# A change to a kernel

A Trainium2 kernel in raw Bass. Each change is traced through the code before it is run; then its result is given, and at the end why.

## The inputs

The reference program's inputs, by name, type and shape:

~~~text
x: float32 [16, 100, 256]
ctx_768: float32 [16, 361, 192]
mask_BxS2_bf1: bool [16, 361]
L0_attn_Wqkv: float32 [768, 256]
L0_attn_bqkv: float32 [768]
L0_attn_Wr: float32 [257, 16]
L0_attn_br: float32 [257]
L0_xattn_W_Q: float32 [256, 256]
L0_xattn_W_K: float32 [192, 256]
L0_xattn_W_V: float32 [192, 256]
L0_xattn_W_O: float32 [256, 256]
L0_xattn_ln_lat_g: float32 [256]
L0_xattn_ln_lat_b: float32 [256]
L0_xattn_ln_in_g: float32 [192]
L0_xattn_ln_in_b: float32 [192]
L0_ffn_U1: float32 [256, 64]
L0_ffn_V1: float32 [64, 1024]
L0_ffn_b1: float32 [1024]
L0_ffn_U2: float32 [1024, 64]
L0_ffn_V2: float32 [64, 256]
L0_ffn_b2: float32 [256]
L1_attn_qkv_w: float32 [768, 256]
L1_attn_qkv_b: float32 [768]
L1_attn_out_w: float32 [256, 256]
L1_attn_out_b: float32 [256]
L1_xattn_Wq: float32 [256, 256]
L1_xattn_Wk: float32 [192, 256]
L1_xattn_Wv: float32 [192, 256]
L1_xattn_Wo: float32 [256, 256]
L1_ffn_router_w: float32 [8, 256]
L1_ffn_router_b: float32 [8]
L1_ffn_w_up: float32 [8, 512, 256]
L1_ffn_w_down: float32 [8, 256, 512]
L1_ffn_shared_w_up: float32 [1, 512, 256]
L1_ffn_shared_w_down: float32 [1, 256, 512]
~~~

## The kernel

This version passes the check below. Parts that the changes do not touch are left out, as marked.

~~~python
from contextlib import ExitStack
import concourse.bass as bass
from concourse import mybir
from concourse.alu_op_type import AluOpType as ALU
ACT = mybir.ActivationFunctionType
AX = mybir.AxisListType.X
F32, BF16, U8 = mybir.dt.float32, mybir.dt.bfloat16, mybir.dt.uint8
F32R = mybir.dt.float32r
B, T, D = 16, 100, 256
S, DC = 361, 192
G = 4
GT = G * T
C = D // 128
CK = DC // 2
JT = [(0, 128), (128, 128), (256, S - 256)]
FF, RANK = 1024, 64
E, F = 8, 512
NE = E + 1
FC = F // 128
NR = 257
# ... lines 21 to 24 left out
PIECES = [0, 0, 1, 0, 2, 1]
WPIECES = [0, 1, 0, 2, 0, 1]
NSTACK = 16 * len(PIECES)
WSLOTS = 3
LAG = 3
# ... lines 30 to 39 stand in the diff
def nth(ring, phase, i):
    before = 0
    for name, uses in USES[ring].items():
        if name == phase:
            assert i < uses, (ring, phase, i)
            return before + i + 1
        before += uses
    raise KeyError(phase)
# ... lines 48 to 76 left out
class Self:
    heads, scale, hgs, keys, tiles, lead = 16, 0.25, 4, T, [(0, T)], 2
    def __init__(self, phase, relative, steps, last, then):
        self.p, self.relative, self.steps, self.last, self.then = phase, relative, steps, last, then
class Cross:
    keys, tiles, relative, last = S, JT, False, {}
    def __init__(self, phase, pre, heads, scale, masked, lead, steps):
        self.p, self.pre, self.heads, self.scale, self.masked = phase, pre, heads, scale, masked
        self.hgs, self.lead, self.steps = heads // 4, lead, steps
CROSS1 = Cross("C1", "P1", 8, float(32 ** -0.5), False, 1, C1_STEPS)
CROSS4 = Cross("C4", "P4", 16, 0.25, True, 2, C4_STEPS)
SELF0, SELF3 = Self("S0", True, S0_STEPS, S0_LAST, CROSS1), Self("S3", False, S3_STEPS, S3_LAST, CROSS4)
# ... lines 89 to 105 left out
def decoder(nc, a, out):
    with ExitStack() as ctx:
        def sb(name, shape, dt=F32):
            return ctx.enter_context(nc.sbuf_tensor(name, shape, dt))
# ... lines 110 to 113 left out
        def sem(name):
            return ctx.enter_context(nc.semaphore(name))
# ... lines 116 to 126 left out
        u2, v2 = sb("u2", [128, FF // 128, 128]), sb("v2", [128, D])
        b1c, one64 = sb("b1c", [128, FF // 128]), sb("one64", [128, 1])
        rw, rb = sb("rw", [128, C, E]), sb("rb", [T, E])
        rank8 = sb("rank8", [T, E])
        sele = sb("sele", [128, E, 128])
        ident = sb("ident", [128, 128])
        identb = sb("identb", [128, 128], BF16)
        mask16, mask32 = sb("mask16", [128, 8]), sb("mask32", [128, 4])
        negones = sb("negones", [T, 128], BF16)
        ones32 = sb("ones32", [128, 32])
        neghalf = sb("neghalf", [128, 4])
        alibi = sb("alibi", [T, 16, T], BF16)
# ... lines 139 to 150 left out
        qbdb = sb("qbdb", [128, 2, 16 * T + HALO], BF16)
# ... lines 152 to 154 left out
        oT = sb("oT", [128, 4, T])
        rec = sb("rec", [T, 16])
# ... lines 157 to 163 stand in the diff
        UNION = 51200
        union, union_r = sb_both("union", [128, UNION // 4])
# ... lines 166 to 183 left out
        vx = region(8672, 128, [2, 3, 512], F32)
        cT = region(20960, CK, [2, 2, S], F32)
        cx = region(26736, 128, [2, 3, DC], F32)
# ... lines 187 to 190 left out
        qtok = region(1600, 128, [GT], F32)
# ... lines 192 to 202 left out
        qp_dram = nc.dram_tensor("q_pieces", (3, D, GT), BF16).ap()
        banks = {r: [ctx.enter_context(nc.psum_tensor(f"{r}_{i}", [128, 512], F32)) for i in range(n)]
                 for r, n in DEPTH.items()}
        def bank(ring, n):
            return banks[ring][(n - 1) % DEPTH[ring]]
# ... lines 208 to 213 stand in the diff
            group_sems.append(s)
            return s
# ... lines 216 to 222 stand in the diff
        half_in = [gsem(f"half_in{i}") for i in range(2 * WSLOTS)]
        down_used = gsem("down_used")
        half_hi, half_lo = gsem("half_hi"), gsem("half_lo")
        x_hi, x_lo = gsem("x_hi"), gsem("x_lo")
        hid_hi_made = gsem("hid_hi_made")
        hid_lo_made = gsem("hid_lo_made")
        pieces_made = gsem("pieces_made")
        kTb_made = gsem("kTb_made")
        qbdb_made = gsem("qbdb_made")
        qbd_made = gsem("qbd_made")
        dshift_made = gsem("dshift_made")
        var_made = gsem("var_made")
        rstd_made = gsem("rstd_made")
        ln_done = gsem("ln_done")
        z_made = gsem("z_made")
        cz_made = gsem("cz_made")
        bias_made = gsem("bias_made")
# ... lines 240 to 254 stand in the diff
        s0_fills = [("content", 0), ("content", 1), ("content", 2), ("rows", 0), ("rows", 1)]
        for u in range(4 * G):
            s0_fills += [("content", u + 3)] if u + 3 < 4 * G else []
            s0_fills += [("rows", u + 2)] if u + 2 < 4 * G else []
        def pa_content(b, hg):
            return nth("pa", "S0", 7 + s0_fills.index(("content", 4 * b + hg)))
# ... lines 261 to 269 left out
        def wait_half_used(engine, k):
# ... lines 271 to 273 left out
            else:
                engine.wait_ge(full["pb"], nth("pb", "M5", e * FC + FC - 1))
        def half_parts(k):
            return wh_slots[k // 2 % WSLOTS][:, k % 2, :], experts_r[:, k // 2 % WSLOTS, k % 2 * 1024:(k % 2 + 1) * 1024]
        def kv_fill(L, b, ring, i):
            per = USES[ring][L.pre]
            if b == 0:
                return nth(ring, L.pre, i)
            return nth(ring, L.p, (2 if ring == "pk0" else 0) + (b - 1) * per + i)
# ... lines 283 to 298 stand in the diff
                for t, n in ((u1, "u1"), (v1, "v1"), (u2, "u2"), (v2, "v2"), (b1c, "b1c")):
                    act.dma_start(t[:], a[n]).then_inc(w_ffn, 16)
                act.dma_start(wqkv[3][:], a["wqkv3"]).then_inc(w_self3, 16)
                act.dma_start(bqk[3][:], a["bqk3"]).then_inc(w_self3, 16)
# ... lines 303 to 308 stand in the diff
                act.dma_start(colmask[0:S - 256, 2, :], a["maskT"][256:S, :]).then_inc(w_cross4, 16)
                act.dma_start(rowmask[:], a["mask"].rearrange("b s -> (b s)").partition_broadcast(T)).then_inc(w_cross4, 16)
# ... lines 311 to 314 left out
            def _(dve):
                nc.vector.memset(negones[:], -1.0).then_inc(made, 1)
                nc.vector.memset(ones32[:], 1.0).then_inc(made, 1)
# ... lines 318 to 324 stand in the diff
                pick = union[0:R, 300:303]
                hb = union[0:R, 400:400 + 130].bitcast(BF16)[:, 0:NR]
                mb = union[0:R, 600:600 + 130].bitcast(BF16)[:, 0:NR]
                lb = union[0:R, 800:800 + 130].bitcast(BF16)[:, 0:NR]
                r = union[0:R, 1000:1000 + NR]
                r2 = union[0:R, 1300:1300 + NR]
# ... lines 331 to 340 left out
                nc.vector.tensor_scalar(r, hb, pick[:, 0:1], None, ALU.mult).then_inc(made, 1)
                dve.wait_ge(made, 12)
                nc.vector.scalar_tensor_tensor(out=r2, in0=mb, scalar=pick[:, 1:2], in1=r, op0=ALU.mult, op1=ALU.add).then_inc(made, 1)
                dve.wait_ge(made, 13)
                nc.vector.scalar_tensor_tensor(out=wstack[:], in0=lb, scalar=pick[:, 2:3], in1=r2, op0=ALU.mult, op1=ALU.add).then_inc(made, 1)
                dve.wait_ge(made, 14)
        with nc.Fori(0, B // G, 1) as g:
# ... lines 348 to 354 stand in the diff
                    sync.dma_start(qp_dram.rearrange("s (c p) t -> p s c t", p=128), pieces[:]).then_inc(pieces_out, 16)
                    sync.wait_ge(pieces_out, 16)
                    for s, piece in enumerate(PIECES):
                        sync.dma_start(qstack[16 * s:16 * s + 16], qp_dram[piece].rearrange("(h d) t -> d h t", d=16)).then_inc(qstack_in, 16)
                    for b in range(G):
                        if b < 2:
                            sync.wait_ge(full["pa"], nth("pa", "S0", 6))
                        else:
                            sync.wait_ge(full["pk1"], kv_fill(CROSS1, b - 2, "pk1", 0))
                            sync.wait_ge(full["pk0"], kv_fill(CROSS1, b - 2, "pk0", 0))
# ... lines 365 to 370 stand in the diff
                        src = a["ctxT"][bass.ds(g * G + b, 1)].rearrange("a d s -> (a d) s")
                        sync.dma_start(cT[:, b % 2, :, :], src.rearrange("(k p) s -> p k s", p=CK)).then_inc(cT_in[b % 2], 16)
                    for k in range(2 * WSLOTS, 2 * NE):
                        wait_half_used(sync, k - 2 * WSLOTS)
                        sync.dma_start(half(k), a["experts"][k // 2][:, k % 2 * 1024:(k % 2 + 1) * 1024]).then_inc(half_in[k % (2 * WSLOTS)], 16)
# ... lines 376 to 382 stand in the diff
                    def claim(ring, n):
                        if n > DEPTH[ring]:
                            pe.wait_ge(done[ring], n - DEPTH[ring])
                        return bank(ring, n)
                    def transpose_x(ph, src, ready, counts):
                        for b in range(G):
                            pe.wait_ge(ready, counts[b])
                            for c, ring in enumerate(("pk0", "pk1")):
                                n = nth(ring, ph, 0)
                                p = claim(ring, n) if b == 0 else bank(ring, n)
                                last = nc.tensor.transpose(p[:, b * T:(b + 1) * T], src[:, b, c * 128:(c + 1) * 128], ident[0:T, 0:T])
                                if b == G - 1:
                                    last.then_inc(full[ring], 1)
                    def wait_xT(ph):
                        pe.wait_ge(done["pk0"], nth("pk0", ph, 0))
                        pe.wait_ge(done["pk1"], nth("pk1", ph, 0))
                    def project_T(ring, n, w, col):
# ... lines 400 to 402 left out
                        last.then_inc(full[ring], 1)
# ... lines 404 to 411 left out
                    def positions():
                        pe.wait_ge(qstack_in, 16 * len(PIECES))
                        pe.wait_ge(pool_step, 1)
                        for k in range(13):
                            ring = "pa" if k % 2 == 0 else "pb"
# ... lines 417 to 448 left out
                    def values(L, b, i):
                        wv_l = wv[1] if L is CROSS1 else wv[4]
                        n = kv_fill(L, b, "pk1", (1 if L is CROSS1 else 0) + i)
                        p = claim("pk1", n)
                        j0, J = JT[i]
                        for k in range(2):
                            last = mm(p[0:J, 0:D], cT[:, b % 2, k, j0:j0 + J], wv_l[:, k, :], start=(k == 0), stop=(k == 1))
                        last.then_inc(full["pk1"], 1)
                    def content(b, hg):
                        pe.wait_ge(qbd_made, QBD["S0"] + b + 1)
                        mm(claim("pa", pa_content(b, hg))[0:T, 0:4 * T], kT[:, hg // 2, b * T:(b + 1) * T], qbd[:, b % 2, hg * 4 * T:(hg + 1) * 4 * T],
                           start=True, stop=True).then_inc(full["pa"], 1)
                    def rows(L, b, hg):
                        s = b % 2
                        if L.relative:
                            pe.wait_ge(done["pa"], pa_content(b, hg))
                            p = claim("pa", pa_max(L, b, hg))
                            for h in range(4):
                                last = nc.tensor.transpose(p[0:T, h * T:(h + 1) * T], s0[:, s, 4 * hg + h, :], ident[0:T, 0:T])
# ... lines 468 to 474 stand in the diff
                            h = 4 * hg + u
                            last = mm(p[:, u * T:(u + 1) * T], qbdb[:, s, h * T:h * T + 128], kTb[:, h // 8, b * T:(b + 1) * T],
                                      start=False, stop=True, skip_group_check=True)
# ... lines 478 to 484 stand in the diff
                        s, d = b % 2, hg_of(L, b, hg)
                        if not L.relative:
                            pe.wait_ge(qbd_made, QBD[L.p] + b + 1)
                        j0, J = L.tiles[j]
                        p = claim("pb", pb_exp(L, b, hg, j))[0:J, 0:4 * T]
# ... lines 490 to 499 left out
                        mm(p, negones[:, 0:J], dshift[:, d % 4, :], start=False, stop=True).then_inc(full["pb"], 1)
# ... lines 501 to 528 left out
                    def epilogue(L, li, b, part):
                        per = 1 if L.relative else 3
# ... lines 531 to 567 left out
                    def attention(L, li):
                        if L.relative:
                            pe.wait_ge(done["pk0"], nth("pk0", "S0", 3))
# ... lines 571 to 586 left out
                        times_v(L, G - 1, L.hgs - 1)
                        for part in range(3):
# ... lines 589 to 599 stand in the diff
                    pe.wait_ge(w_cross1, 96)
                    attention(SELF0, 0)
                    transpose_x("X1", z, z_made, [b + 1 for b in range(G)])
                    wait_xT("X1")
# ... lines 604 to 610 left out
                    pe.wait_ge(done["pk0"], nth("pk0", "F2", 0))
                    NF = FF // 128
                    n_po = nth("po", "F2", 0)
                    for i in range(NF + LAG):
                        if i < NF:
                            n = nth("pb", "F2", i)
                            mm(claim("pb", n)[:, 0:GT], v1[:, i * 128:(i + 1) * 128], ptok, start=True, stop=True).then_inc(full["pb"], 1)
                        if i >= LAG:
                            f = i - LAG
                            if f == 0:
                                claim("po", n_po)
                            pe.wait_ge(done["pb"], nth("pb", "F2", f))
                            last = mm(bank("po", 1)[:, 0:GT], u2[:, f, :], hid[:, f, :], start=(f == 0), stop=(f == NF - 1))
# ... lines 624 to 632 stand in the diff
                    attention(SELF3, 3)
                    transpose_x("X4", x, ln_done, [LN["S3"] + b + 1 for b in range(G)])
                    wait_xT("X4")
                    for i in range(C):
                        project_T("pk0", nth("pk0", "C4", i), wq[4], 128 * i)
# ... lines 638 to 650 left out
                    for i in range(chunks + LAG):
# ... lines 652 to 661 left out
                        if i >= LAG:
# ... lines 663 to 669 left out
                            for k, (w, hs) in enumerate(steps):
                                for c in range(C):
                                    last = mm(yb[c][:, 0:GT], w[:, c * 128:(c + 1) * 128], hs, start=(u == 0 and k == 0), stop=(u == chunks - 1 and k == 2))
                                    if u == chunks - 1 and k == 2:
                                        last.then_inc(full["pa"], 1)
                            if f == FC - 1 and e + WSLOTS < NE:
                                last.then_inc(down_used, 1)
                        if i == FC:
# ... lines 678 to 682 left out
                            pe.wait_ge(done["pk0"], nth("pk0", "M5", 0))
                        if i % FC == 0 and 0 < i < chunks:
# ... lines 685 to 688 left out
                                pe.wait_ge(done["pk1"], nth("pk1", "X5", 0))
                            mm(bank("pk1", 1)[:, 0:GT], sele[:, e, :], ctop, start=True, stop=True).then_inc(full["pk1"], 1)
# ... lines 691 to 700 stand in the diff
                    def copy_xT(ph):
                        n = nth("pk0", ph, 0)
                        act.wait_ge(full["pk0"], n)
                        fn(xT[:, 0, :], bank("pk0", n)[:, 0:GT], ACT.Copy).then_inc(done["pk0"], 1)
                    def project_q(L):
                        for c in range(C):
                            n = nth("pk0", L.p, c)
                            act.wait_ge(full["pk0"], n)
                            fn(qT[:, c, :], bank("pk0", n)[:, 0:GT], ACT.Copy).then_inc(done["pk0"], 1)
                    def self_project(li, L):
                        for i in range(4):
                            n = nth("pk0", L.p, i)
                            act.wait_ge(full["pk0"], n)
                            dst = (qT if i < C else kT)[:, i % C, :]
                            fn(dst, bank("pk0", n)[:, 0:GT], ACT.Identity, bias=bqk[li][:, i:i + 1]).then_inc(done["pk0"], 1)
# ... lines 716 to 725 left out
                    def attention(L):
                        for u in range(G * L.hgs):
# ... lines 728 to 731 left out
                            for j, (j0, J) in enumerate(L.tiles):
                                n = pb_exp(L, b, hg, j)
                                act.wait_ge(full["pb"], n)
                                src, dst = bank("pb", n)[0:J, 0:4 * T], pT[0:J, d % 3, j, :]
# ... lines 736 to 758 left out
                    for k in range(1, 13, 2):
                        n = nth("pb", "S0", k // 2)
                        act.wait_ge(full["pb"], n)
                        fn(pos[:, :, 8 * k:8 * k + 8], bank("pb", n)[0:T, :].rearrange("p (i m) -> p m i", i=8), ACT.Copy).then_inc(done["pb"], 1)
# ... lines 763 to 766 left out
                    fn(xT[:, 0, :], bank("pk0", n)[:, 0:GT], ACT.Identity, bias=lat_gb[:, 2:3], scale=lat_gb[:, 0:1]).then_inc(done["pk0"], 1)
# ... lines 768 to 773 left out
                    fn(ptok, bank("pk0", n)[:, 0:GT], ACT.Copy).then_inc(done["pk0"], 1)
                    for i in range(FF // 128):
                        n = nth("pb", "F2", i)
                        act.wait_ge(full["pb"], n)
                        fn(hid[:, i, :], bank("pb", n)[:, 0:GT], ACT.Gelu_apprx_tanh, bias=b1c[:, i:i + 1]).then_inc(done["pb"], 1)
# ... lines 779 to 785 stand in the diff
                    project_q(CROSS4)
                    attention(CROSS4)
# ... lines 788 to 792 left out
                    for i in range(NE * FC + 1):
                        if i < NE * FC:
                            if i == FC + 1:
                                n = nth("pk0", "M5", 0)
                                act.wait_ge(full["pk0"], n)
                                fn(ctop[0:E, :], bank("pk0", n)[0:E, 0:GT], ACT.Copy).then_inc(done["pk0"], 1)
                            n = nth("pb", "M5", i)
                            act.wait_ge(full["pb"], n)
                            fn(hid[:, i % 4, :], bank("pb", n)[:, 0:GT], ACT.Silu).then_inc(done["pb"], 1)
                        if i > 0:
                            if i - 1 < FC:
                                act.wait_ge(done["pb"], nth("pb", "M5", i - 1))
# ... lines 805 to 812 left out
                def _(pool):
                    steps = [0]
                    def block_diagonal(L, b):
                        per = L.heads // C
                        m = mask16 if per == 8 else mask32
                        for c in range(C):
                            dst = qbd[:, b % 2, c * per * T:(c + 1) * per * T].rearrange("p (h t) -> p h t", h=per)
                            q = qT[:, c, b * T:(b + 1) * T].unsqueeze(1).broadcast_to([128, per, T])
                            ins = nc.gpsimd.tensor_tensor(dst, q, m[:].unsqueeze(2).broadcast_to([128, per, T]), ALU.mult)
                        ins.then_inc(qbd_made, 1)
                    def diagonal_shifts(L, b, hg):
# ... lines 824 to 828 left out
                        dst = dshift[:, d % 4, :].rearrange("p (h t) -> p h t", h=4)
# ... lines 830 to 837 left out
                    def inverse_std(what, b):
                        r = ASK[(what, b)]
                        P, n = (128, 3) if what == "cx" else (T, 1)
                        pool.wait_ge(var_made, r + 1)
                        nc.gpsimd.tensor_scalar(vare[0:P, r % 4, 0:n], mv[0:P, r % 4, 0:n, 1], EPS, None, ALU.add).then_inc(pool_step, 1)
                        steps[0] += 1
                        pool.wait_ge(pool_step, steps[0])
                        nc.gpsimd.tensor_tensor(rstd[0:P, r % 4, 0:n], vare[0:P, r % 4, 0:n], neghalf[0:P, 0:n], ALU.pow).then_inc(rstd_made, 1)
                    def attention(L):
                        ph = L.p
                        pool.wait_ge(done["pk0"], nth("pk0", ph, C - 1))
                        block_diagonal(L, 0)
                        for hg in range(L.lead):
                            diagonal_shifts(L, 0, hg)
                        if L.relative:
# ... lines 853 to 858 stand in the diff
                                inverse_std(ph, b - 1)
                            if u + L.lead < G * L.hgs:
                                diagonal_shifts(L, (u + L.lead) // L.hgs, (u + L.lead) % L.hgs)
                            if L is CROSS1 and hg == 0 and b + 2 < G:
                                inverse_std("cx", b + 2)
                            if L is CROSS1 and b > 0 and hg == L.hgs - 1:
                                inverse_std(ph, b - 1)
                            if L.relative and hg == 0 and b + 2 < G:
                                pool.wait_ge(full["pa"], pa_content(b, 3))
# ... lines 868 to 872 left out
                        if L is not SELF0:
                            inverse_std(ph, G - 1)
# ... lines 875 to 885 stand in the diff
                    attention(CROSS4)
                    for k in range(2 * NE):
# ... lines 888 to 892 left out
                def _(dve):
                    v = nc.vector
                    steps = [0]
                    def then(ins):
                        ins.then_inc(dve_step, 1)
                        steps[0] += 1
                        dve.wait_ge(dve_step, steps[0])
                    def copy_xT(ph):
                        n = nth("pk1", ph, 0)
                        dve.wait_ge(full["pk1"], n)
                        v.tensor_copy(xT[:, 1, :], bank("pk1", n)[:, 0:GT]).then_inc(done["pk1"], 1)
                    def moments(src, what, b):
                        r = ASK[(what, b)]
                        then(v.bn_stats(bn6[0:T, r % 4, :], src))
                        v.bn_aggr(mv[0:T, r % 4, 0, :], bn6[0:T, r % 4, :]).then_inc(var_made, 1)
                    def normalised(dst, src, what, b, signal):
# ... lines 909 to 921 stand in the diff
                            dve.wait_ge(full["pk1"], n)
                            v.tensor_tensor(v16[:, b, :, 0:16], bank("pk1", n)[0:T, 0:D].rearrange("p (h d) -> p h d", h=16),
                                            bv[li][:].rearrange("p (h d) -> p h d", h=16), ALU.add).then_inc(done["pk1"], 1)
                    def context_stats(b):
# ... lines 926 to 934 stand in the diff
                    def context_normalised(b):
                        s, r = b % 2, ASK[("cx", b)]
                        dve.wait_ge(rstd_made, r + 1)
                        for j, (j0, J) in enumerate(JT):
                            ins = v.tensor_scalar(cx[0:J, s, j, :], cx[0:J, s, j, :], mv[0:J, r % 4, j, 0:1], rstd[0:J, r % 4, j:j + 1], ALU.subtract, ALU.mult)
                            if j < 2:
                                then(ins)
                        ins.then_inc(cz_made, 1)
                    def turned(L, b):
                        n = kv_fill(L, b, "pk1", 0)
                        dve.wait_ge(full["pk1"], n)
                        v.tensor_scalar(cT[:, b % 2, 1, :], bank("pk1", n)[0:CK, 0:S], in_gb[:, 1:2], in_gb[:, 3:4], ALU.mult, ALU.add).then_inc(done["pk1"], 1)
                    def values(L, b, i):
                        s, (j0, J) = b % 2, JT[i]
                        n = kv_fill(L, b, "pk1", (1 if L is CROSS1 else 0) + i)
                        dve.wait_ge(full["pk1"], n)
                        src = bank("pk1", n)[0:J, 0:D]
# ... lines 952 to 957 stand in the diff
                        dve.wait_ge(done["pk0"], kv_fill(L, b, "pk0", USES["pk0"][L.pre] - 1))
                        v.tensor_copy(kxTb[:, b % 2, :, 0:S], kxT[:, b % 2, :, :]).then_inc(kTb_made, 1)
                    def mask_bias(b, batch):
                        row = rowmask[:, bass.ds(batch * S, S)]
                        v.tensor_scalar(rowbias[:, b % 2, :], row, 1.0, BIG, ALU.subtract, ALU.mult).then_inc(bias_made, 1)
                        for P, j0, j1 in ((128, 0, 2), (S - 256, 2, 3)):
                            col = colmask[0:P, j0:j1, bass.ds(batch, 1)].rearrange("p j a -> p (j a)")
                            v.tensor_scalar(colbias[0:P, b % 2, j0:j1], col, 1.0, BIG * CROSS4.scale, ALU.subtract, ALU.mult).then_inc(bias_made, 1)
# ... lines 966 to 978 stand in the diff
                        v.scalar_tensor_tensor(
                            out=s0[:, b % 2, 4 * hg:4 * hg + 4, :], in0=bank("pa", n)[0:T, 0:4 * T].rearrange("p (h t) -> p h t", h=4), scalar=SELF0.scale,
                            in1=pos.rearrange("p (h b) t -> p h b t", b=G)[:, 4 * hg:4 * hg + 4, b, :],
                            op0=ALU.mult, op1=ALU.add).then_inc(done["pa"], 1)
                    def wait_shift(L, b):
                        if b > 1:
                            dve.wait_ge(dshift_made, hg_of(L, b - 2, L.hgs - 1) + 1)
                    def row_maxima(L, b, hg):
# ... lines 987 to 989 left out
                        dve.wait_ge(full["pa"], n)
                        v.tensor_reduce(shift[:, b % 2, 4 * hg:4 * hg + 4], bank("pa", n)[0:T, 0:4 * T].rearrange("p (h t) -> p h t", h=4), AX, ALU.max).then_inc(done["pa"], 1)
                    def head_maxima(L, b, h):
# ... lines 993 to 997 left out
                        dve.wait_ge(full["pa"], n)
                        src, dst = bank("pa", n)[0:T, 0:S], shift[:, b % 2, h:h + 1]
                        if L.masked:
                            v.tensor_tensor_reduce(masked[:, h % 2, :], src, rowbias[:, b % 2, :], 1.0, -3.4e38, ALU.add, ALU.max, dst).then_inc(done["pa"], 1)
                        else:
                            v.tensor_reduce(dst, src, AX, ALU.max).then_inc(done["pa"], 1)
                    def epilogue(L, b, part):
                        per = 1 if L.relative else 3
                        if part == 0:
# ... lines 1007 to 1009 left out
                            H = L.heads
                            if L is CROSS1:
                                sums = p.rearrange("p (i r) -> p i r", r=32)[:, 8:16, 0]
                                heads = p[:, 0:D].rearrange("p (h d) -> p h d", h=H)
                            else:
                                sums = p.rearrange("p (i r) -> p i r", r=32)[:, :, 16]
                                heads = p.rearrange("p (i r) -> p i r", r=32)[:, :, 0:16]
                            then(v.reciprocal(rec[:, 0:H], sums))
# ... lines 1018 to 1024 stand in the diff
                        elif part == 1:
                            n = nth("ps", L.p, per * b + 1)
                            dve.wait_ge(full["ps"], n)
                            v.tensor_copy(onT[:].rearrange("p c t -> p (c t)"), bank("ps", n)[:, 0:C * T]).then_inc(done["ps"], 1)
# ... lines 1029 to 1064 left out
                    def attention(L):
# ... lines 1066 to 1078 left out
                        for u in range(G * L.hgs):
                            b, hg = divmod(u, L.hgs)
                            if L is SELF0 and b >= 2 and hg == 0:
                                context_stats(b - 2)
# ... lines 1083 to 1095 stand in the diff
                            normalised(z[:, 3, :], x[:, 3, :], "z", 3, z_made)
                            return
# ... lines 1098 to 1103 stand in the diff
                        n = nth("pk1", "S0", b)
                        dve.wait_ge(full["pk1"], n)
                        v.tensor_tensor(v16[:, b, :, 0:16], bank("pk1", n)[0:T, 0:D].rearrange("p (h d) -> p h d", h=16),
                                        bv[0][:].rearrange("p (h d) -> p h d", h=16), ALU.add).then_inc(done["pk1"], 1)
                        if b == 1:
                            dve.wait_ge(done["pk0"], nth("pk0", "S0", C - 1))
# ... lines 1110 to 1114 left out
                    for k in range(0, 13, 2):
                        n = nth("pa", "S0", k // 2)
                        w = min(8, T - 8 * k)
                        dve.wait_ge(full["pa"], n)
                        v.tensor_copy(pos[:, :, 8 * k:8 * k + w], bank("pa", n)[0:T, 0:64 * w].rearrange("p (i m) -> p m i", i=w)).then_inc(done["pa"], 1)
                    dve.wait_ge(done["pa"], nth("pa", "S0", 6))
                    dve.wait_ge(done["pb"], nth("pb", "S0", 5))
                    dve.wait_ge(w_cross1, 96)
                    attention(SELF0)
                    n = nth("pk1", "X1", 0)
                    dve.wait_ge(full["pk1"], n)
# ... lines 1126 to 1143 stand in the diff
                    copy_xT("X4")
                    attention(CROSS4)
# ... lines 1146 to 1148 left out
                    dve.wait_ge(pv_done, hg_of(CROSS4, G - 1, 3) + 1)
# ... lines 1150 to 1158 left out
                    v.tensor_tensor(c[0], bank("ps", n)[0:T, 0:G * E].rearrange("p (b e) -> p b e", b=G),
                                    rb[:].unsqueeze(1).broadcast_to([T, G, E]), ALU.add).then_inc(done["ps"], 1)
# ... lines 1161 to 1180 left out
                    v.tensor_tensor(c[11], c[7], over_e(top[:, 24:28]), ALU.mult).then_inc(comb_made, 1)
                    for i in range(NE * FC + 1):
                        if FC <= i < NE * FC:
                            e = i // FC - 1
                            if i % FC == 0:
                                dve.wait_ge(full["pk1"], nth("pk1", "M5", e))
                            dve.wait_ge(done["pb"], nth("pb", "M5", i))
                            v.tensor_tensor(hid[:, i % 4, :], hid[:, i % 4, :], bank("pk1", 1)[:, 0:GT], ALU.mult).then_inc(gated, 1)
# ... lines 1189 to 1191 left out
                            v.tensor_tensor(hid_lo[:, (i - 1) % 4, :], h, hid_hi[:, (i - 1) % 4, :].bitcast(F32), ALU.subtract).then_inc(hid_lo_made, 1)
                    for i in range(C):
# ... lines 1194 to 1209 stand in the diff
    import concourse.bacc as bacc
    from concourse.bass_utils import run_bass_kernel_spmd
# ... lines 1212 to 1255 left out
    a["rank8"] = np.tile(np.arange(E, 0, -1, dtype=f32), (T, 1))
# ... lines 1257 to 1276 left out
~~~

## The check

Each version is built for the chip and then run in the instruction-level simulator with its race detector on. The run must end, and the outputs must be finite and agree with the reference within bounds. A version can fail by a data race, a semaphore race, a deadlock, NaN or inf, wrong values, a read of memory that it has not written, or a refusal by the build. The simulator fills memory that was never written with NaN and refuses most reads of bytes that still belong to an earlier tile. The race detector takes semaphore waits and drains, with what follows from them, as order. Queue order serves between TensorE's matmuls and transposes, except in the row-tile case below; on another engine it does not order a compute instruction's write after an earlier compute instruction's read, whatever the distance. It also counts as data races, when nothing orders them, two engines on one PSUM bank and 32-partition quadrant, reads included; two matmuls from different row tiles of one tiling mode into one bank and quadrant; and two Pool instructions in which different Q7 cores both read or both write the same 16 partitions, the cores being counted from each operand's start partition. A wait on an engine's compute instruction covers its earlier compute instructions. Most reads of SBUF or PSUM bytes last written under another tensor's name are refused, padding included.

## Change 1, to the kernel above

~~~diff
--- before.py
+++ after.py
@@ -30,10 +30,10 @@
 USES = {
     "pk0": dict(X0=1, S0=4, P1=3, X1=1, C1=2 + 9, X2=1, F2=1, X3=1, S3=4, P4=2, X4=1, C4=2 + 6, X5=1, M5=1),
     "pk1": dict(X0=1, S0=4, P1=4, X1=1, C1=12, X2=1, X3=1, S3=4, P4=3, X4=1, C4=9, X5=1, M5=E),
-    "pa": dict(S0=7 + 32, C1=32, S3=16, C4=64, M5=2),
+    "pa": dict(S0=7 + 32, C1=32, F2=4, S3=16, C4=64, M5=2 + 4),
     "pb": dict(S0=6 + 16, C1=24, F2=8, S3=16, C4=48, M5=NE * FC),
     "po": dict(S0=4, C1=4, F2=1, S3=4, C4=4),
-    "ps": dict(S0=4, C1=12, F2=4, S3=12, C4=12, M5=5),
+    "ps": dict(S0=4, C1=12, S3=12, C4=12, M5=1),
     "pv": dict(S0=16, C1=8, S3=16, C4=16),
 }
 DEPTH = {"pa": 2, "pb": 2, "pk0": 1, "pk1": 1, "po": 1, "ps": 1}
@@ -157,7 +157,7 @@
         o = sb("o", [T, D])
         onT = sb("onT", [128, C, T])
         y = sb("y", [T, 2, D])
-        bn6 = sb("bn6", [128, 4, 6])
+        bn6, bn6_cx = sb("bn6", [128, 4, 6]), sb("bn6_cx", [128, 3, 6])
         mv = sb("mv", [128, 4, 3, 2])
         vare = sb("vare", [128, 4, 3])
         rstd = sb("rstd", [128, 4, 3])
@@ -208,6 +208,7 @@
         w_const, w_self0, w_cross1 = sem("w_const"), sem("w_self0"), sem("w_cross1")
         w_ffn, w_self3, w_cross4, w_router = sem("w_ffn"), sem("w_self3"), sem("w_cross4"), sem("w_router")
         made = sem("made")
+        x_in, y_out = sem("x_in"), sem("y_out")
         group_sems = []
         def gsem(name):
             s = sem(name)
@@ -216,7 +217,6 @@
         full = {r: gsem(f"{r}_full") for r in DEPTH}
         done = {r: gsem(f"{r}_done") for r in DEPTH}
         pv_done = gsem("pv_done")
-        x_in, y_out = gsem("x_in"), gsem("y_out")
         cx_in = [gsem("cx_in0"), gsem("cx_in1")]
         cT_in = [gsem("cT_in0"), gsem("cT_in1")]
         pieces_out, qstack_in = gsem("pieces_out"), gsem("qstack_in")
@@ -240,15 +240,16 @@
         gated = gsem("gated")
         logit_made, exp_made = gsem("logit_made"), gsem("exp_made")
         comb_made = gsem("comb_made")
+        vx_ones = gsem("vx_ones")
         dve_step, pool_step = gsem("dve_step"), gsem("pool_step")
         LN = {"S0": 0, "C1": 4, "F2": 8, "S3": 12, "C4": 16, "M5": 20}
-        asked = [("S0", 0), ("cx", 0), ("S0", 1), ("cx", 1), ("S0", 2), ("z", 0), ("z", 1), ("z", 2), ("S0", 3), ("z", 3)]
+        asked = [("S0", 0), ("z", 0), ("cx", 0), ("S0", 1), ("z", 1), ("cx", 1), ("S0", 2), ("z", 2), ("S0", 3), ("z", 3)]
         asked += [("cx", 2), ("cx", 3)] + [("C1", b) for b in range(G)]
         for ph in ("F2", "S3", "C4", "M5"):
             asked += [(ph, b) for b in range(G)]
         ASK = {k: i for i, k in enumerate(asked)}
         QBD = {"S0": 0, "C1": 4, "S3": 8, "C4": 12}
-        QBDB = {"C1": 0, "S3": 4, "C4": 8}
+        QBDB = {"C1": 0, "S3": 8, "C4": 16}
         KTB = {"C1": 0, "S3": 4, "C4": 5}
         def hg_of(L, b, hg):
             return {"S0": 0, "C1": 16, "S3": 24, "C4": 40}[L.p] + b * L.hgs + hg
@@ -283,16 +284,18 @@
         with nc.Block() as block:
             @block.sync
             def _(sync):
-                for t, n in ((ident, "ident"), (mask16, "mask16"), (mask32, "mask32"), (one64, "one64"),
-                             (neghalf, "neghalf"), (rank8, "rank8"), (alibi, "alibi")):
-                    sync.dma_start(t[:], a[n]).then_inc(w_const, 16)
-                sync.dma_start(union[0:NSTACK + 3, 0:NR], a["wr_stack"]).then_inc(w_const, 16)
-                sync.dma_start(union[0:NSTACK + 3, 300:303], a["w_pick"]).then_inc(w_const, 16)
+                sync.dma_start(z[:], a["x"][0:G].rearrange("b t d -> t b d")).then_inc(x_in, 16)
+                sync.dma_start(ident[:], a["ident"]).then_inc(w_const, 16)
                 sync.dma_start(wqkv[0][:], a["wqkv0"]).then_inc(w_self0, 16)
                 sync.dma_start(bqk[0][:], a["bqk0"]).then_inc(w_self0, 16)
                 sync.dma_start(bv[0][:], a["bv0"].partition_broadcast(T)).then_inc(w_self0, 16)
+                sync.dma_start(union[0:NSTACK + 3, 0:NR], a["wr_stack"]).then_inc(w_const, 16)
+                sync.dma_start(union[0:NSTACK + 3, 300:303], a["w_pick"]).then_inc(w_const, 16)
+                for t, n in ((mask16, "mask16"), (mask32, "mask32"), (one64, "one64"), (neghalf, "neghalf"), (rank8, "rank8")):
+                    sync.dma_start(t[:], a[n]).then_inc(w_const, 16)
             @block.scalar
             def _(act):
+                act.wait_ge(w_self0, 48)
                 for t, n in ((wq[1], "wq1"), (wk[1], "wk1"), (wv[1], "wv1"), (wo[1], "wo1"),
                              (lat_gb, "lat_gb"), (in_gb, "in_gb")):
                     act.dma_start(t[:], a[n]).then_inc(w_cross1, 16)
@@ -303,6 +306,7 @@
                 act.dma_start(bv[3][:], a["bv3"].partition_broadcast(T)).then_inc(w_self3, 16)
                 act.dma_start(bo3[:], a["bo3"].partition_broadcast(T)).then_inc(w_self3, 16)
                 act.dma_start(wo[3][:], a["wo3"]).then_inc(w_self3, 16)
+                act.dma_start(alibi[:], a["alibi"]).then_inc(w_self3, 16)
                 for t, n in ((wq[4], "wq4"), (wk[4], "wk4"), (wv[4], "wv4"), (wo[4], "wo4")):
                     act.dma_start(t[:], a[n]).then_inc(w_cross4, 16)
                 act.dma_start(colmask[:, 0:2, :], a["maskT"][0:256, :].rearrange("(j p) b -> p j b", p=128)).then_inc(w_cross4, 16)
@@ -318,7 +322,7 @@
                 nc.vector.memset(v16[:], 1.0).then_inc(made, 1)
                 nc.vector.memset(qbdb[:], 0.0).then_inc(made, 1)
                 nc.vector.memset(mv[:], 1.0).then_inc(made, 1)
-                dve.wait_ge(w_const, 144)
+                dve.wait_ge(w_const, 128)
                 nc.vector.tensor_copy(identb[:], ident[:]).then_inc(made, 1)
                 R = NSTACK + 3
                 w = union[0:R, 0:NR]
@@ -348,7 +352,6 @@
             with nc.Block() as block:
                 @block.sync
                 def _(sync):
-                    sync.dma_start(x[:], a["x"][bass.ds(g * G, G)].rearrange("b t d -> t b d")).then_inc(x_in, 16)
                     for k in range(2 * WSLOTS):
                         sync.dma_start(half(k), a["experts"][k // 2][:, k % 2 * 1024:(k % 2 + 1) * 1024]).then_inc(half_in[k], 16)
                     sync.wait_ge(pieces_made, 1)
@@ -365,6 +368,9 @@
                         src = a["ctx"][bass.ds(g * G + b, 1)].rearrange("a s d -> (a s) d")
                         sync.dma_start(cx[:, b % 2, 0:2, :], src[0:256, :].rearrange("(j p) d -> p j d", p=128)).then_inc(cx_in[b % 2], 16)
                         sync.dma_start(cx[0:S - 256, b % 2, 2, :], src[256:S, :]).then_inc(cx_in[b % 2], 16)
+                    sync.wait_ge(full["pk0"], nth("pk0", "X1", 0))
+                    sync.wait_ge(full["pk1"], nth("pk1", "X1", 0))
+                    sync.dma_start(z[:], a["x"][bass.ds((g + 1) % (B // G) * G, G)].rearrange("b t d -> t b d")).then_inc(x_in, 16)
                     for b in range(G):
                         L, u = (CROSS1, b + 2) if b < 2 else (CROSS4, b - 2)
                         sync.wait_ge(full["pk1"], kv_fill(L, u, "pk1", USES["pk1"][L.pre] - 1))
@@ -376,7 +382,6 @@
                     for b in range(G):
                         sync.wait_ge(ln_done, LN["M5"] + b + 1)
                         sync.dma_start(out[bass.ds(g * G + b, 1)].rearrange("a t d -> (a t) d"), x[:, b, :]).then_inc(y_out, 16)
-                    sync.wait_ge(y_out, 16 * G)
                 @block.tensor
                 def _(pe):
                     mm = nc.tensor.matmul
@@ -468,7 +473,7 @@
                             last.then_inc(full["pa"], 1)
                             return
                         pe.wait_ge(kTb_made, KTB[L.p] + 1)
-                        pe.wait_ge(qbdb_made, QBDB[L.p] + b + 1)
+                        pe.wait_ge(qbdb_made, QBDB[L.p] + 2 * b + hg // 2 + 1)
                         p = claim("pa", pa_max(L, b, hg))
                         mm(p[:, 0:4 * T], identb[0:T, :], alibi[:, 4 * hg:4 * hg + 4, :].rearrange("p h t -> p (h t)"), start=True, stop=True)
                         for u in range(4):
@@ -478,7 +483,7 @@
                         last.then_inc(full["pa"], 1)
                     def head(L, b, h):
                         pe.wait_ge(kTb_made, KTB[L.p] + b + 1)
-                        pe.wait_ge(qbdb_made, QBDB[L.p] + b + 1)
+                        pe.wait_ge(qbdb_made, QBDB[L.p] + 2 * b + h // (L.heads // C) + 1)
                         mm(claim("pa", pa_max(L, b, h))[:, 0:S], qbdb[:, b % 2, h * T:h * T + 128], kxTb[:, b % 2, h // (L.heads // C), 0:S],
                            start=True, stop=True).then_inc(full["pa"], 1)
                     def exp_scores(L, b, hg, j):
@@ -589,11 +594,10 @@
                             epilogue(L, li, G - 1, part)
                     def three_products(parts):
                         return [(0, parts[0]), (1, parts[0]), (0, parts[1])]
-                    pe.wait_ge(w_const, 144)
+                    pe.wait_ge(w_const, 128)
                     pe.wait_ge(w_self0, 48)
                     pe.wait_ge(made, 14)
-                    pe.wait_ge(x_in, 16)
-                    transpose_x("X0", x, x_in, [16] * G)
+                    transpose_x("X0", z, x_in, [(g + 1) * 16] * G)
                     wait_xT("X0")
                     self_project(0, SELF0)
                     positions()
@@ -624,9 +628,9 @@
                     last.then_inc(full["po"], 1)
                     pe.wait_ge(done["po"], n_po)
                     for b in range(G):
-                        p = claim("ps", nth("ps", "F2", b))
-                        mm(p[0:T, 0:D], qtok[:, b * T:(b + 1) * T], v2[:], start=True, stop=True).then_inc(full["ps"], 1)
-                    pe.wait_ge(w_self3, 80)
+                        p = claim("pa", nth("pa", "F2", b))
+                        mm(p[0:T, 0:D], qtok[:, b * T:(b + 1) * T], v2[:], start=True, stop=True).then_inc(full["pa"], 1)
+                    pe.wait_ge(w_self3, 96)
                     transpose_x("X3", x, ln_done, [LN["F2"] + b + 1 for b in range(G)])
                     wait_xT("X3")
                     self_project(3, SELF3)
@@ -691,10 +695,10 @@
                     for i in range(C):
                         pe.wait_ge(done["pa"], nth("pa", "M5", i))
                     for b in range(G):
-                        p = claim("ps", nth("ps", "M5", 1 + b))
+                        p = claim("pa", nth("pa", "M5", C + b))
                         for c in range(C):
                             last = nc.tensor.transpose(p[0:T, c * 128:(c + 1) * 128], yT[:, c, b * T:(b + 1) * T], ident[:, :])
-                        last.then_inc(full["ps"], 1)
+                        last.then_inc(full["pa"], 1)
                 @block.scalar
                 def _(act):
                     fn = nc.scalar.activation
@@ -779,7 +783,7 @@
                     act.wait_ge(full["po"], 1)
                     fn(qtok, bank("po", 1)[:, 0:GT], ACT.Identity, bias=one64[:]).then_inc(done["po"], 1)
                     copy_xT("X3")
-                    act.wait_ge(w_self3, 80)
+                    act.wait_ge(w_self3, 96)
                     self_project(3, SELF3)
                     attention(SELF3)
                     copy_xT("X4")
@@ -853,6 +857,8 @@
                             block_diagonal(L, 1)
                         for u in range(G * L.hgs):
                             b, hg = divmod(u, L.hgs)
+                            if L is SELF0 and hg == 0 and b >= 2:
+                                inverse_std("z", b - 2)
                             if L is SELF0 and hg == 1 and b >= 2:
                                 inverse_std("cx", b - 2)
                             if L.hgs == 4 and b > 0 and hg == L.hgs - 1:
@@ -875,11 +881,13 @@
                     pool.memset(qstack[NSTACK:NSTACK + 3], 1.0).then_inc(pool_step, 1)
                     steps[0] += 1
                     pool.wait_ge(pool_step, 1)
-                    pool.wait_ge(w_const, 144)
+                    pool.wait_ge(w_const, 128)
                     attention(SELF0)
-                    for what, b in (("z", 0), ("z", 1), ("z", 2), ("S0", 3), ("z", 3)):
+                    for what, b in (("z", 2), ("S0", 3), ("z", 3)):
                         inverse_std(what, b)
                     attention(CROSS1)
+                    pool.wait_ge(pv_done, hg_of(CROSS1, G - 1, 1) + 1)
+                    pool.memset(vx[:], 1.0).then_inc(vx_ones, 1)
                     for b in range(G):
                         inverse_std("F2", b)
                     attention(SELF3)
@@ -909,13 +917,24 @@
                         r = ASK[(what, b)]
                         dve.wait_ge(rstd_made, r + 1)
                         v.tensor_scalar(dst, src, mv[0:T, r % 4, 0, 0:1], rstd[0:T, r % 4, 0:1], ALU.subtract, ALU.mult).then_inc(signal, 1)
-                    def add_x(src, b, ring_n=None):
-                        ins = v.tensor_tensor(y[:, b % 2, :], src, x[:, b, :], ALU.add)
+                    def add_x(src, b, ring_n=None, ring="ps", residual=None):
+                        ins = v.tensor_tensor(y[:, b % 2, :], src, (x if residual is None else residual)[:, b, :], ALU.add)
                         if ring_n is None:
                             then(ins)
                         else:
-                            ins.then_inc(done["ps"], 1)
-                            dve.wait_ge(done["ps"], ring_n)
+                            ins.then_inc(done[ring], 1)
+                            dve.wait_ge(done[ring], ring_n)
+                    def sums_and_norms(ph, first):
+                        for b in range(G + 1):
+                            if b < G:
+                                n = nth("pa", ph, first + b)
+                                if b > 1:
+                                    dve.wait_ge(ln_done, LN[ph] + b - 1)
+                                dve.wait_ge(full["pa"], n)
+                                add_x(bank("pa", n)[0:T, 0:D], b, n, "pa")
+                                moments(y[:, b % 2, :], ph, b)
+                            if b > 0:
+                                normalised(x[:, b - 1, :], y[:, (b - 1) % 2, :], ph, b - 1, ln_done)
                     def self_values(li, L):
                         for b in range(G):
                             n = nth("pk1", L.p, b)
@@ -926,9 +945,9 @@
                         s, r = b % 2, ASK[("cx", b)]
                         dve.wait_ge(cx_in[s], 32 * (b // 2 + 1))
                         for j, (j0, J) in enumerate(JT):
-                            then(v.bn_stats(bn6[0:J, j, :], cx[0:J, s, j, :]))
+                            then(v.bn_stats(bn6_cx[0:J, j, :], cx[0:J, s, j, :]))
                         for j, (j0, J) in enumerate(JT):
-                            ins = v.bn_aggr(mv[0:J, r % 4, j, :], bn6[0:J, j, :])
+                            ins = v.bn_aggr(mv[0:J, r % 4, j, :], bn6_cx[0:J, j, :])
                             if j < 2:
                                 then(ins)
                         ins.then_inc(var_made, 1)
@@ -952,6 +971,7 @@
                         if L is CROSS1:
                             ins = v.tensor_copy(vx[0:J, s, i, 0:D], src)
                         else:
+                            dve.wait_ge(vx_ones, 1)
                             ins = v.tensor_copy(vx[0:J, s, i, :].rearrange("p (h d) -> p h d", h=16)[:, :, 0:16], src.rearrange("p (h d) -> p h d", h=16))
                         ins.then_inc(done["pk1"], 1)
                     def keys_bf16(L, b):
@@ -966,13 +986,12 @@
                     def q_bf16(L, b):
                         per = L.heads // C
                         m = mask16 if per == 8 else mask32
-                        if b == 0:
-                            dve.wait_ge(done["pk0"], nth("pk0", L.p, C - 1))
                         for c in range(C):
+                            if b == 0:
+                                dve.wait_ge(done["pk0"], nth("pk0", L.p, c))
                             dst = qbdb[:, b % 2, c * per * T:(c + 1) * per * T].rearrange("p (h t) -> p h t", h=per)
                             q = qT[:, c, b * T:(b + 1) * T].unsqueeze(1).broadcast_to([128, per, T])
-                            ins = v.tensor_tensor(dst, q, m[:].unsqueeze(2).broadcast_to([128, per, T]), ALU.mult)
-                        ins.then_inc(qbdb_made, 1)
+                            v.tensor_tensor(dst, q, m[:].unsqueeze(2).broadcast_to([128, per, T]), ALU.mult).then_inc(qbdb_made, 1)
                     def content(b, hg):
                         n = pa_content(b, hg)
                         dve.wait_ge(full["pa"], n)
@@ -1018,7 +1037,7 @@
                             v.tensor_tensor(o[:].rearrange("p (h d) -> p h d", h=H), heads, rec[:, 0:H].unsqueeze(2).broadcast_to([T, H, D // H]), ALU.mult).then_inc(done["ps"], 1)
                             if L.relative:
                                 dve.wait_ge(done["ps"], n)
-                                add_x(o[:], b)
+                                add_x(o[:], b, residual=z)
                                 moments(y[:, b % 2, :], L.p, b)
                         elif L.relative:
                             return
@@ -1083,13 +1102,14 @@
                             for slot in range(len(L.tiles) + 1):
                                 steps_beside(L, b, hg, slot)
                             if L is SELF0 and b >= 2 and hg == 1:
+                                normalised(z[:, b - 2, :], x[:, b - 2, :], "z", b - 2, z_made)
                                 context_normalised(b - 2)
+                            if L is SELF0 and b >= 1 and hg == 3:
+                                dve.wait_ge(ln_done, b)
+                                moments(x[:, b - 1, :], "z", b - 1)
                         if L is SELF0:
-                            for b in range(3):
-                                moments(x[:, b, :], "z", b)
                             epilogue(L, G - 1, 0)
-                            for b in range(3):
-                                normalised(z[:, b, :], x[:, b, :], "z", b, z_made)
+                            normalised(z[:, 2, :], x[:, 2, :], "z", 2, z_made)
                             normalised(x[:, 3, :], y[:, 1, :], "S0", 3, ln_done)
                             dve.wait_ge(ln_done, LN["C1"])
                             moments(x[:, 3, :], "z", 3)
@@ -1098,6 +1118,8 @@
                         for part in range(3):
                             epilogue(L, G - 1, part)
                         normalised(x[:, G - 1, :], y[:, (G - 1) % 2, :], L.p, G - 1, ln_done)
+                    dve.wait_ge(x_in, (g + 1) * 16)
+                    dve.wait_ge(y_out, g * (16 * G))
                     copy_xT("X0")
                     dve.wait_ge(w_self0, 48)
                     for b in range(G):
@@ -1126,18 +1148,12 @@
                     v.tensor_scalar(xT[:, 1, :], bank("pk1", n)[:, 0:GT], lat_gb[:, 1:2], lat_gb[:, 3:4], ALU.mult, ALU.add).then_inc(done["pk1"], 1)
                     attention(CROSS1)
                     copy_xT("X2")
-                    for b in range(G):
-                        n = nth("ps", "F2", b)
-                        dve.wait_ge(full["ps"], n)
-                        add_x(bank("ps", n)[0:T, 0:D], b, n)
-                        moments(y[:, b % 2, :], "F2", b)
-                        normalised(x[:, b, :], y[:, b % 2, :], "F2", b, ln_done)
+                    sums_and_norms("F2", 0)
                     copy_xT("X3")
-                    dve.wait_ge(w_self3, 80)
+                    dve.wait_ge(w_self3, 96)
                     self_values(3, SELF3)
                     dve.wait_ge(done["pk0"], nth("pk0", "S3", 3))
                     v.tensor_copy(kTb[:], kT[:]).then_inc(kTb_made, 1)
-                    then(v.memset(vx[:, :, :, :], 1.0))
                     attention(SELF3)
                     dve.wait_ge(w_cross4, 112)
                     mask_bias(0, g * G)
@@ -1194,16 +1210,13 @@
                         n = nth("pa", "M5", i)
                         dve.wait_ge(full["pa"], n)
                         v.tensor_copy(yT[:, i, :], bank("pa", n)[:, 0:GT]).then_inc(done["pa"], 1)
-                    for b in range(G):
-                        n = nth("ps", "M5", 1 + b)
-                        dve.wait_ge(full["ps"], n)
-                        add_x(bank("ps", n)[0:T, 0:D], b, n)
-                        moments(y[:, b % 2, :], "M5", b)
-                        normalised(x[:, b, :], y[:, b % 2, :], "M5", b, ln_done)
+                    sums_and_norms("M5", C)
             nums = [s.num for s in group_sems]
             assert max(nums) - min(nums) == len(nums) - 1
             nc.gpsimd.sem_clear(range(min(nums), max(nums) + 1))
             nc.all_engine_barrier()
+        nc.sync.wait_ge(y_out, 16 * B)
+        nc.sync.wait_ge(x_in, 16 * (B // G + 1))
 def kernel(**inputs):
     import numpy as np
     import ml_dtypes
~~~

### Trace

1. Hunks in order.
- USES: pa gains F2=4 and M5=2+4; ps drops F2 and goes from M5=5 to M5=1.
- New buffer `bn6_cx`.
- `x_in`, `y_out` leave the cleared group; `vx_ones` joins it.
- `asked` is reordered; QBDB becomes 0, 8, 16.
- Setup DMAs: z is loaded from x, alibi goes to w_self3, w_const total 128.
- Sync: z prefetch after X1; the y_out wait is dropped and final waits added after the loop.
- PE: rows and head wait on half-q counts; X0 transposes z; F2 and M5 tails use pa.
- Pool: z deviations move into the loop; `vx` memset moves here.
- DVE: `sums_and_norms`, residual z, q_bf16 increments per chunk, z moments in the loop, waits for x_in and y_out at the top.

2. Setup counts. w_const takes ident, wr_stack, w_pick and five small tensors: 8 × 16 = 128, matching DVE, PE and Pool. w_self3 had five DMAs, and alibi makes 96, which all three waits name. The printed alibi read is in the non-relative branch of `rows`, after PE's `wait_ge(w_self3, 96)`. These agree.

3. x_in across groups. Setup gives 16, and each group adds 16 after X1. Group g waits (g+1)·16: 16 in group 0, 48 in group 2, 64 in group 3. The last prefetch wraps to group 0, and the final wait is 16·5 = 80. The next prefetch is issued only after X1, which depends on X0, so no early increment can meet the wait. y_out: 4·16 per group, DVE waits g·64, end 256. Both semaphores are outside the clear.

4. Can the z prefetch overwrite a live z? Sync waits for both X1 fills, and PE waited z_made for all four b first. The residual reads `residual=z` sit under `L.relative`, true for SELF0 only, and precede z_made on DVE. The two full waits close it as far as the printed readers go. Whether z shares bytes with the union is in left-out lines.

5. Order of deviations. Pool runs S0 0 at (1,3); z 0, cx 0, S0 1 at (2,0), (2,1), (2,3); z 1, cx 1, S0 2 in b=3; then z 2, S0 3, z 3. That is `asked`. DVE asks z 0 after (1,3), cx 0 at (2,0), z 1 after (2,3), cx 1 at (3,0), z 2 after (3,3), consistent with this. Slots r%4: z 1 (r=4) reuses slot 0, whose rstd was waited for by x 0's normalisation. cx 1 (r=5) reuses z 0's slot, waited for at (2,1). z 2 (r=7) reuses S0 1's slot, covered because `ln_done` 3 includes x 1. The exact slot of each normalisation is left out.

6. Could z 0 hang? DVE at (2,1) waits rstd 2, and Pool produces it at u=8, before cx 0 at u=9, for which DVE already waited at this same place. Its var_made comes at the end of (1,3). No new cycle appears.

7. `bn6_cx`: all three bn_stats are waited through `then`. The first two bn_aggr are too, and the third precedes the next context's bn_stats j=2 by two waits. No overlap.

8. `sums_and_norms`: F2 uses four pa fills, M5 fills C..C+3. For b=2, y[:,0] is overwritten after `ln_done` ≥ LN+1, meaning normalisation 0 has finished reading it. Each add waits for its own done["pa"]. Bank claims n−2 follow. Closed.

9. `vx` memset on Pool waits pv_done 24, the total through C1, so the old reads are finished. DVE waits vx_ones before refilling. Whether an F2 region such as hid overlaps bytes 8672..20960 is in left-out lines, so nothing is concluded.

10. q_bf16 now signals per chunk. For S3, per = 8 and C = 2. Chunk 0 writes columns 0..799 of `qbdb[:, b % 2]` and increments to 8+2b+1. Chunk 1 writes 800..1599 and increments to 8+2b+2. In `rows`, PE waits `QBDB + 2*b + hg // 2 + 1`. At hg=1 that is 8+2b+1, chunk 0 only. Do heads 4..7 read only chunk 0? The operand is `qbdb[:, s, h*T:h*T + 128]`, 128 columns wide, while T is 100. Head 7 reads 700..827, so columns 800..827 belong to chunk 1.

11. Does another wait cover that write for S3, b=0, hg=1? The kTb wait is KTB+1; that copy is issued before `attention(SELF3)`, hence before q_bf16(0). The claim of pa waits done n−2. hg=0 is S3's first pa fill and hg=1 its second, so n−2 is F2's last fill, whose done precedes q_bf16 too. The identb/alibi matmul adds no wait. The qk and value projections wait on earlier drains. So nothing printed orders DVE's chunk-1 write against PE's read. Previously the single increment followed both chunks, and that order is lost.

12. `head` in C1 has the same window: h=3 reads 300..427 with chunk 1 starting at 400. For b=0 the claim there needs done of head 1, which DVE drains after q_bf16(0), assuming that order in the left-out lines; this one may be covered. S3 has no such cover, since hg=1 falls inside the two-bank depth.

13. Consequence. The extra 28 output rows are p[100:128], while row_maxima reads `[0:T]`, so the numbers would probably not change. Values are finite too: setup zeroed qbdb. The access itself is still a read of SBUF bytes that another engine writes with no wait between. The Trainium skill's architecture overview states that engines run in parallel and unsynchronised access to the same memory is a hazard.

14. Weighing: counts, prefetch and ask order hold. The chunked signal with the 128-column halo read leaves PE and DVE unordered on columns 800..827 in S3, whatever the schedule. The expected failure is the race detector reporting a data race on qbdb.

Verdict before the run: it fails with a data race (chance of passing: 6 in 100).

### Result

The version failed with a data race.

~~~text
RaceCondition: Single-core race (core 0)
READ(qbdb) without proper synchronization with prior op WRITE(qbdb) which is DVE instruction #249, but this READ is only synchronized with DVE instructions through #248.
Prior Instruction I-4773 : DVE TensorTensor wait:S[pk0_done]>=25 out=[dt.bfloat16@qbdb_set+800:[[3256, 128], [1, 800]]] in=[dt.float32@qT_set+400:[[800, 128], [0, 8], [1, 100]], dt.float32@mask16_set:[[8, 128], [1, 8], [0, 100]]] op=AluOpType.mult  update:S[qbdb_made]++1
Current Instruction I-1518 :  PE Matmult out=[dt.float32@pa_0_set+300:[[512, 128], [1, 100]]] in=[dt.bfloat16@kTb_set:[[800, 128], [1, 100]], dt.bfloat16@qbdb_set+700:[[3256, 128], [1, 128]]] start_tensor_calc=False stop_tensor_calc=True tile_size=(128, 128) tile_position=(0, 0)  update:S[pa_full]++1
~~~

## Trying a fix

Steps 10 and 11 found this. The PE read at `qbdb_set+700`, 128 wide, is head 7; DVE #249, writing from +800 after `pk0_done` 25, is S3's chunk 1. The PE wait in `rows` must count the chunk under the halo; `head` (step 12) is mended too.

~~~diff
--- before.py
+++ after.py
@@ -474,5 +474,5 @@
                             return
                         pe.wait_ge(kTb_made, KTB[L.p] + 1)
-                        pe.wait_ge(qbdb_made, QBDB[L.p] + 2 * b + hg // 2 + 1)
+                        pe.wait_ge(qbdb_made, QBDB[L.p] + 2 * b + min(hg + 1, L.hgs - 1) // 2 + 1)
                         p = claim("pa", pa_max(L, b, hg))
                         mm(p[:, 0:4 * T], identb[0:T, :], alibi[:, 4 * hg:4 * hg + 4, :].rearrange("p h t -> p (h t)"), start=True, stop=True)
@@ -484,5 +484,5 @@
                     def head(L, b, h):
                         pe.wait_ge(kTb_made, KTB[L.p] + b + 1)
-                        pe.wait_ge(qbdb_made, QBDB[L.p] + 2 * b + h // (L.heads // C) + 1)
+                        pe.wait_ge(qbdb_made, QBDB[L.p] + 2 * b + min(h + 1, L.heads - 1) // (L.heads // C) + 1)
                         mm(claim("pa", pa_max(L, b, h))[:, 0:S], qbdb[:, b % 2, h * T:h * T + 128], kxTb[:, b % 2, h // (L.heads // C), 0:S],
                            start=True, stop=True).then_inc(full["pa"], 1)
~~~

In `rows`, hg=0 still waits for chunk 0 alone, since head 3 ends at column 427, while hg=1 to 3 wait for both. In `head`, the last head of chunk 0 now waits for both; `min` keeps the last head at two increments. DVE issues both chunks together without waiting on these fills, so no cycle should arise. The main risk is a second fault in C4, M5 or a later group, which the first run did not reach. Chance of passing: 77 in 100.

The patched version passed the check.

The run confirms that the two waits remove the reported race and that no other fault shows in the simulator; the patched version was not run on a chip. The patch cures the fault. It gives up only the overlap between chunk 1's write and hg=1 in `rows`. hg=0 keeps its own. The `head` edit was not tested alone, so its need is not proven.

## Why change 1 failed

The rule that decides the case is the checker's: a read must be ordered after another engine's write by a wait or a drain, or by what follows from them. In the kernel before the change, one `qbdb_made` increment followed both chunks, so a wait for `QBDB[L.p] + b + 1` covered the halo columns too.

On a chip the race is real, but by the code its bytes feed only output rows 100..127. `row_maxima` reads `[0:T]`, and `qbdb` was zeroed at setup, so the result should be unharmed; this was not run.

The trace in hindsight. Steps 10 and 11 decided it and hold. Recounted: S3's second `pa` fill is 39+32+4+2=77, so its claim needs fill 75, F2's last, as step 11 says. Step 12's cover for `head` at b=0 rests on left-out lines and stays open; the patched version widens that wait too. Steps 4, 5 and 9 also leaned on left-out lines (union overlap, the slot of each normalisation, regions under `vx`); the patched version passing with those parts unchanged supports them in the simulator only.

To carry over. When one completion signal is split into per-chunk signals, compute each consumer's full read range, padding or halo columns included, and order the read after every chunk it touches, not only the chunk its index falls in. A wait on the last of those chunks gives that order when one engine writes them in turn; no further wait is needed where an existing wait already gives it.
